# A change to a kernel

A Trainium2 kernel in raw Bass. Each change is traced through the code before it is run; then its result is given, and at the end why.

## The inputs

From the reference program:

~~~python
kernel_name = 'mk_metaformer_d4_conv_nchw512_r4_a529e8'
~~~

The reference program's inputs, by name, type and shape:

~~~text
x: float32 [4, 128, 16, 16]
L0_conv_w_top: float32 [16, 128, 1, 1]
L0_conv_b_top: float32 [16]
L0_conv_w_center: float32 [16, 128, 1, 1]
L0_conv_b_center: float32 [16]
L0_conv_w_bottom: float32 [128, 128, 3, 3]
L0_conv_b_bottom: float32 [128]
L0_conv_w_out: float32 [128, 128, 3, 3]
L0_conv_b_out: float32 [128]
L0_ffn_gate_w: float32 [1, 128, 8]
L0_ffn_experts: float32 [8, 128, 128]
L1_conv_K_w: float32 [49, 128]
L1_conv_K_b: float32 [49]
L1_conv_conv0_w: float32 [128, 128]
L1_conv_conv0_b: float32 [128]
L1_conv_ln_w: float32 [128, 7, 7]
L1_conv_ln_b: float32 [128, 7, 7]
L1_conv_conv1_w: float32 [128, 128]
L1_conv_conv1_b: float32 [128]
L1_ffn_Wg: float32 [128, 8]
L1_ffn_W1: float32 [8, 128, 512]
L1_ffn_W2: float32 [8, 512, 128]
L2_conv_w_offset: float32 [3, 1, 3]
L2_conv_w_deform: float32 [1, 1, 3]
L2_conv_b_deform: float32 [1]
L2_ffn_Wg: float32 [128, 8]
L2_ffn_W1: float32 [8, 128, 512]
L2_ffn_b1: float32 [8, 512]
L2_ffn_W2: float32 [8, 512, 128]
L2_ffn_b2: float32 [8, 128]
L3_conv_conv_w: float32 [128, 1, 1, 1]
L3_conv_scale: float32 [1]
L3_conv_wf: float32 [1]
L3_ffn_w1: float32 [8, 128, 256]
L3_ffn_b1: float32 [8, 256]
L3_ffn_w2: float32 [8, 256, 128]
L3_ffn_b2: float32 [8, 128]
L3_ffn_wg: float32 [128, 8]
L3_ffn_bg: float32 [8]
~~~

## The kernel

This version passes the check below. Parts that the changes do not touch are left out, as marked.

~~~python
from contextlib import ExitStack
import numpy as np
import concourse.bass as bass
from concourse import mybir
F32 = mybir.dt.float32
F32R = mybir.dt.float32r
BF16 = mybir.dt.bfloat16
ALU = mybir.AluOpType
ACT = mybir.ActivationFunctionType
AX = mybir.AxisListType
C = 128
B = 4
SIDE = 16
PIX = SIDE * SIDE
N = B * PIX
HALF = N // 2
# ... lines 17 to 19 left out
E = 8
# ... lines 21 to 28 left out
FREQ = (GRID * GRID - 1) // 2
QF = -(-(1 + 3 * FREQ) // C)
PARAM = {}
for _name, _cols in [
    ("b_bottom", 1), ("b_out", 1), ("b_top", 1), ("b_center", 1), ("w_top", PAB), ("w_center", PAB),
    ("gate_w", E), ("K_w", KK), ("K_b", 1), ("conv0_w", C), ("conv0_b", 1), ("ln_w", KK), ("ln_b", KK),
    ("conv1_w", C), ("conv1_b", C), ("Wg1", E), ("w_offset", 9), ("w_deform", 3), ("b_deform", 1),
    ("Wg2", E), ("L2_b1", E * 4), ("L2_b2", E), ("conv_w", C), ("scale", 1), ("wf", 1),
    ("wg3", E), ("bg3", E), ("L3_b1", E * 2), ("L3_b2", E),
]:
    PARAM[_name] = (sum(c for _, c in PARAM.values()), _cols)
PARAM_COLS = sum(c for _, c in PARAM.values())
CONST = {}
for _name, _cols in [("center", C), ("mean", C), ("eps6", 1), ("eps5", 1), ("ident", C), ("ones", C),
                     ("minus_i", 1), ("shift", 3 * C), ("base", 3 * C)]:
    CONST[_name] = (sum(c for _, c in CONST.values()), _cols)
NORM_CONSTS = CONST["ident"][0]
CONST_COLS = sum(c for _, c in CONST.values())
BLOCKS = 6
UNITS = BLOCKS * E
WIDE = 4 * E
MOE = [
    dict(layer=1, ln=3, q=4, act="Silu", router="Wg1", b1=None, b2=None),
    dict(layer=2, ln=5, q=4, act="Gelu", router="Wg2", b1="L2_b1", b2="L2_b2"),
    dict(layer=3, ln=7, q=2, act="Relu", router="wg3", b1="L3_b1", b2="L3_b2"),
]
START_CLOCK = 7
LAST_COLUMNS = (slice(0, HALF // 2), slice(HALF // 2, HALF))
SLOTS = 4
EARLY = 4
LN_EPS = ["eps6", "eps5"] * 4
SIGNALS = [
# ... lines 61 to 67 stand in the diff
    "bottom_done", "bottom_biased", "bottom_turned", "bottom_ready", "mixed", "mix_added", "mix_hi", "mix_lo",
    "out_conv_done", "x1_ready",
    "gates_done", "expert_out", "expert_kept", "sink_in", "sink_sum", "plan_turned", "plan_ready",
    "gate_ready", "gated", "gated_sum", "pool_gated", "pool_sum",
    "picked", "picked_turned", "combined", "combined_turned", "x2_ready",
    "keys_done", "key_max", "key_exp", "key_diag", "key_turned", "key_ready", "img_turned", "img_ready_act", "img_ready_dve",
    "filt_done", "filt_in", "filt0_done", "stat_in", "stat_sum", "filt_rstd_ln", "filt_rstd", "filt_act", "filt1_done", "filt1_ready",
    "img_freq", "img_freq_kept", "filt_freq", "freq_mult", "img_back", "x3_ready",
    "pooled_in", "offset_done", "pos_ready", "dist_done", "hat_ready", "deform_done", "deform_exp", "x5_ready",
    "alpha_in", "one_added", "sal_done", "sal_rectified", "sal_ready", "sal_sig", "x7_ready",
    "logits_done", "exp_in", "exp_out", "routed", "route_turned", "rows_ready",
    "w_split", "hidden_sums", "hidden", "hidden_hi_act", "hidden_lo", "part_sums", "scaled",
    "state_added", "last_sums", "last_scaled", "last_added",
]
def metaformer(nc, dram, out):
    ctx = ExitStack()
    with ctx:
        def sb(name, shape, dt=F32, scope=ctx):
            return scope.enter_context(nc.sbuf_tensor(name, shape, dt))
        s = {name: ctx.enter_context(nc.semaphore(name)) for name in SIGNALS}
        x = sb("x", [C, N])
        xn = sb("xn", [C, N])
        xh = sb("xh", [C, N], F32R)
        xl = sb("xl", [C, N], F32R)
        sq = sb("sq", [C, N])
        rstd = sb("rstd", [C, N])
        par = sb("par", [C, PARAM_COLS])
        cst = sb("cst", [C, CONST_COLS])
        quiet = sb("quiet", [C, 512], BF16)
        wa = sb("wa", [C, E, 1024])
        dft_x = sb("dft_x", [C, 2, QF * C])
        dft_k = sb("dft_k", [KK, QF * C])
# ... lines 100 to 119 left out
            wb = sb("wb", [C, E, 1024], scope=scope)
        picked = bot[0:E, :]
        with ExitStack() as scope:
            img_t = sb("img_t", [C, TT, C], scope=scope)
            key_d = sb("key_d", [KK, B, KK], scope=scope)
            keye = sb("keye", [KK, N], scope=scope)
            key_t = sb("key_t", [C, TT, KK], scope=scope)
            filt = sb("filt", [C, 4, B, KK], scope=scope)
            filt_t = sb("filt_t", [KK, B * C], scope=scope)
            img_f = sb("img_f", [C, QF, B * C], scope=scope)
            prod_f = sb("prod_f", [C, QF, B * C], scope=scope)
        with ExitStack() as scope:
            hidh = sb("hidh", [C, 2, 4, 512], F32R, scope)
            hidl = sb("hidl", [C, 2, 4, 512], F32R, scope)
            rows = sb("rows", [E, N], scope=scope)
            scores_all = sb("scores_all", [C, SLOTS, HALF], scope=scope)
            parts = sb("parts", [C, 2, HALF], scope=scope)
            pos = sb("pos", [C, 6, C], scope=scope)
            hat = sb("hat", [C, 6, C], scope=scope)
            spread = sb("spread", [C, 2, C], scope=scope)
            wh_all = sb("wh_all", [C, E, 1024], F32R, scope)
            wl_all = sb("wl_all", [C, E, 1024], F32R, scope)
        fm = sq[:, 0:HALF]
        at = [0]
        def piece(cols, rows=C):
            at[0] += cols
            assert at[0] <= 1024
            return small[0:rows, at[0] - cols:at[0]]
        mx, mx4, mxd, nmx, es, rs = piece(4), piece(1, B), piece(4, B), piece(4), piece(4), piece(4)
        plan, r8, r8b, top8 = piece(64), piece(8), piece(8), piece(8, E)
        pick_w, cnt = piece(64), piece(8)
        kmx, kbias, kes, krs = [piece(4, KK) for _ in range(4)]
# ... lines 152 to 158 stand in the diff
            return par[0:rows, at0:at0 + cols]
        def k(name, rows=C):
            at0, cols = CONST[name]
            return cst[0:rows, at0:at0 + cols]
        ident = k("ident")
        def half(t, h):
            return t[:, h * HALF:(h + 1) * HALF]
        def bank(n, rows=C, cols=512, first=0):
            return ps[0:rows, n, first:first + cols]
        def f32(t):
            return t.bitcast(F32)
        def tiles(t):
            return t.rearrange("p (t e) -> p t e", e=E)
        def over(t, n):
            return t.unsqueeze(2).to_broadcast([t.shape[0], t.shape[1], n])
        def again(t, n):
            return t.unsqueeze(1).to_broadcast([t.shape[0], n, t.shape[1]])
        def inside(t, b):
# ... lines 177 to 182 stand in the diff
            return 2 + h if n < 3 else 5 if (n, h) == (3, 1) else 7
        def work(t, n, h):
            return half(t, h) if n < 4 else t[:, 0:HALF]
        def x_ready(eng, version, h):
            if version == 0:
                eng.wait_ge(s[f"x{h}_loaded"], 16)
            elif version in (4, 6, 8):
                eng.wait_ge(s["state_added"], E * (version - 3 + h))
            else:
                eng.wait_ge(s[f"x{version}_ready"], h + 1)
        def wait_count(eng, name, value):
            if not isinstance(value, int) or value > 0:
                eng.wait_ge(s[name], value)
        def chunks(n):
            return 4 * min(n, WIDE) + 2 * max(n - WIDE, 0)
        def widths(n):
            return 4 if n < WIDE else 2
        def sums_bank(n, f):
            return f if n < WIDE else n % 2 * 2 + f
        def sums_free(n, f):
            if n <= WIDE:
                return chunks(n - 1) + f + 1 if n else 0
            return chunks(n - 2) + (2 if n == WIDE + 1 else 0) + f + 1
        def ends_half(n):
            return n % E == E - 1 and n < 4 * E
        def part_bank(n):
            return 4 + n % 2 if n < 5 * E else (4, 5, 7, 6)[n % 4]
        block = ctx.enter_context(nc.Block())
        @block.sync
        def _(sp):
            def spread_scores(k):
                m, h = divmod(k, 2)
                sp.wait_ge(s["rows_ready"], k + 1)
                sp.dma_start(dram["rows"][m][:, h * HALF:(h + 1) * HALF], half(rows, h)).then_inc(s["rows_stored"], 16)
                sp.wait_ge(s["rows_stored"], 16 * (k + 1))
                for n in range(k * E, (k + 1) * E):
# ... lines 219 to 224 left out
                    sp.dma_start(scores_all[:, slot, :], dram["rows"][m, e:e + 1, h * HALF:(h + 1) * HALF]
                                 .to_broadcast([C, HALF])).then_inc(s[f"scores{slot}_in"], 16)
            sp.dma_start(cst[:, 0:NORM_CONSTS], dram["consts"][:, 0:NORM_CONSTS]).then_inc(s["norm_consts_loaded"], 16)
            for h in range(2):
                sp.dma_start(half(x, h).rearrange("p (b n) -> p b n", b=2),
                             dram["x"][2 * h:2 * h + 2].rearrange("b c n -> c b n")).then_inc(s[f"x{h}_loaded"], 16)
            sp.dma_start(par[:], dram["params"]).then_inc(s["params_loaded"], 16)
            sp.dma_start(w33[:, 0], dram["w_bottom"]).then_inc(s["wb_loaded"], 16)
            sp.dma_start(cst[:, NORM_CONSTS:], dram["consts"][:, NORM_CONSTS:]).then_inc(s["consts_loaded"], 16)
            sp.dma_start(w33[:, 1], dram["w_out"]).then_inc(s["wo_loaded"], 16)
            sp.dma_start(we[:], dram["w_experts"]).then_inc(s["we_loaded"], 16)
            sp.dma_start(wa[:], dram["moe1"]).then_inc(s["moe1_loaded"], 16)
            sp.dma_start(dft_x[:], dram["dft_x"]).then_inc(s["dft_loaded"], 16)
            sp.dma_start(dft_k[:], dram["dft_k"]).then_inc(s["dft_loaded"], 16)
            sp.dma_start(dft_o[:], dram["dft_o"]).then_inc(s["dft_loaded"], 16)
            spread_scores(0)
            spread_scores(1)
            spread_scores(2)
            sp.wait_ge(s["w_split"], 2 * E)
            sp.dma_start(wa[:, :, 0:512], dram["moe3"]).then_inc(s["moe3_loaded"], 16)
            spread_scores(3)
            spread_scores(4)
            spread_scores(5)
            x_ready(sp, 8, 0)
            sp.dma_start(out[0:2].rearrange("b c n -> c b n"),
                         half(x, 0).rearrange("p (b n) -> p b n", b=2)).then_inc(s["stored"], 16)
            sp.wait_ge(s["last_added"], 1)
            sp.dma_start(out[2:3].rearrange("b c n -> c b n"), x[:, 2 * PIX:3 * PIX].unsqueeze(1)).then_inc(s["stored"], 16)
            x_ready(sp, 8, 1)
            sp.dma_start(out[3:4].rearrange("b c n -> c b n"), x[:, 3 * PIX:4 * PIX].unsqueeze(1)).then_inc(s["stored"], 16)
            sp.wait_ge(s["stored"], 48)
# ... lines 256 to 261 stand in the diff
                pool.tensor_copy(hi, src).then_inc(s["pool_step"], 1)
                pool.wait_ge(s["pool_step"], n)
                pool.tensor_tensor(lo, src, f32(hi), ALU.subtract).then_inc(done, 1)
            pool.wait_ge(s["wb_loaded"], 16)
            split(w33h[:, 0], w33l[:, 0], w33[:, 0], s["wb_split"], 1)
            pool.wait_ge(s["wo_loaded"], 16)
            split(w33h[:, 1], w33l[:, 1], w33[:, 1], s["wo_split"], 2)
            pool.wait_ge(s["we_loaded"], 16)
            split(weh[:], wel[:], we[:], s["we_split"], 3)
            gated = wb[:, POOL_T:TT]
            pool.wait_ge(s["expert_kept"], 2 * TT)
            pool.wait_ge(s["gate_ready"], 1)
            for t in range(POOL_T, TT):
                tile = wb[:, t, :].rearrange("p (e c) -> p e c", c=C)
                pool.tensor_tensor(tile, tile, over(gate[:, t * E:(t + 1) * E], C), ALU.mult).then_inc(s["pool_gated"], 1)
            pool.wait_ge(s["pool_gated"], TT - POOL_T)
            for i, w in enumerate((4 * C, 2 * C)):
                pool.tensor_tensor(gated[:, :, 0:w], gated[:, :, 0:w], gated[:, :, w:2 * w], ALU.add).then_inc(s["pool_sum"], 1)
                pool.wait_ge(s["pool_sum"], i + 1)
            pool.tensor_tensor(sq.rearrange("p (t c) -> p t c", c=C)[:, POOL_T:TT, :], gated[:, :, 0:C],
                               gated[:, :, C:2 * C], ALU.add).then_inc(s["pool_sum"], 1)
            def split_expert(e, w):
                pool.tensor_copy(wh_all[:, e, 0:w], wa[:, e, 0:w])
                pool.drain()
                for first in range(0, w, 512):
                    cols = slice(first, first + 512)
                    last = pool.tensor_tensor(wl_all[:, e, cols], wa[:, e, cols], f32(wh_all[:, e, cols]), ALU.subtract)
                last.then_inc(s["w_split"], 1)
            def add_part(n):
                h = n // E % 2
                if ends_half(n):
                    pool.wait_ge(s["state_added"], n + 1)
                    return
# ... lines 295 to 300 stand in the diff
                split_expert(e, 1024)
            pool.wait_ge(s["norm_lo"], 6)
            for n in range(E):
                for e in range(EARLY + 2 * n, min(EARLY + 2 * n + 2, E)):
                    split_expert(e, 1024)
                add_part(n)
# ... lines 307 to 318 stand in the diff
                add_part(n)
        @block.tensor
        def _(pe):
            def mm3(o, wh, wl, xhi, xlo, start=True, stop=True):
                pe.matmul(o, wh, xhi, start=start, stop=False)
                pe.matmul(o, wl, xhi, start=False, stop=False)
                return pe.matmul(o, wh, xlo, start=False, stop=stop)
            def center(n, h):
                x_ready(pe, n, h)
                pe.matmul(bank(center_bank(n, h)), k("center"), half(x, h), start=True, stop=True).then_inc(s["centered"], 1)
            def variance(n, h):
                pe.wait_ge(s["squared"], seq(n, h))
                pe.matmul(bank(variance_bank(n, h)), k("mean"), work(sq, n, h), start=True, stop=True).then_inc(s["variance"], 1)
            def norm(n, halves=(0, 1)):
                for h in halves:
                    center(n, h)
                for h in halves:
                    variance(n, h)
            def keep_clock(n, b):
                for _ in range(n):
                    pe.matmul(bank(b), quiet[:, 0:C], quiet[:], start=True, stop=True)
            pe.wait_ge(s["quiet_zero"], 1)
            keep_clock(START_CLOCK, 7)
            pe.wait_ge(s["norm_consts_loaded"], 16)
            norm(0)
            pe.wait_ge(s["params_loaded"], 16)
            for h in range(2):
                pe.wait_ge(s["normed"], h + 1)
                window = xp[:, 2 * h:2 * h + 2, 1:1 + SIDE, 1:1 + SIDE]
                for w, b0 in (("w_top", 0), ("w_center", 2)):
                    pe.matmul(bank(b0 + h, PAB), p(w), window, start=True, stop=True).then_inc(s["proj_done"], 1)
# ... lines 350 to 399 left out
            conv33(0, xph, xpl, s["norm_hi"], s["norm_lo"], 0, s["bottom_done"],
                   between={**{(0, 4 + b): lambda b=b: scores(b) for b in range(B)}, (1, 0): turn_max, (1, 1): spread_max,
                            (1, 3): lambda: turn_bottom(0), (1, 5): lambda: sum_exp(0), (1, 6): lambda: mix(0)})
            def gates(h):
                pe.wait_ge(s["normed"], 3 + h)
# ... lines 405 to 410 left out
            conv33(1, xph, xpl, s["mix_hi"], s["mix_lo"], 0, s["out_conv_done"],
                   between={(0, 2): lambda: turn_bottom(1), (0, 3): lambda: sum_exp(1), (0, 4): lambda: mix(1),
                            (1, 2): lambda: center(1, 0), (1, 4): lambda: variance(1, 0)})
# ... lines 414 to 416 left out
            pe.wait_ge(s["norm_hi"], 4)
            pe.wait_ge(s["norm_lo"], 4)
# ... lines 419 to 458 left out
            for h in range(2):
                pe.wait_ge(s["normed"], 5 + h)
# ... lines 461 to 523 left out
            def logits(kb):
                m, h = divmod(kb, 2)
                pe.wait_ge(s["normed"], seq(MOE[m]["ln"], h))
                if kb == 1:
                    pe.wait_ge(s["exp_in"], 1)
                for t in range(4):
                    last = pe.matmul(bank(7, cols=E, first=t * E), half(xn, h)[:, t * C:(t + 1) * C], p(MOE[m]["router"]),
                                     start=True, stop=True)
                last.then_inc(s["logits_done"], 1)
            def turn_route(kb):
                h = kb % 2
                pe.wait_ge(s["routed"], kb + 1)
                if kb == 1:
                    pe.wait_ge(s["rows_ready"], 1)
                for t in range(4):
                    last = pe.transpose(bank(6 if kb < 2 else 7, E, C, t * C), wgt[:, (4 * h + t) * E:(4 * h + t + 1) * E], ident)
                last.then_inc(s["route_turned"], 1)
            def front(n, chunks_of=None):
# ... lines 542 to 544 left out
                for f in range(q_n) if chunks_of is None else chunks_of:
                    if f == 0:
                        if e == 0:
                            pe.wait_ge(s["norm_hi"], 4 + kb + 1)
                            pe.wait_ge(s["norm_lo"], 4 + kb + 1)
# ... lines 550 to 554 left out
            def part_free(n):
                if n == 0:
                    pe.wait_ge(s["normed"], seq(3, 1))
# ... lines 558 to 607 left out
            def offsets(h):
                pe.wait_ge(s["pooled_in"], h + 1)
                pe.wait_ge(s["normed"], seq(4, h))
# ... lines 611 to 629 left out
            logits(0)
            front(0)
            logits(1)
            for n in range(E):
                first_half(n)
                second_half(n)
                if n == 0:
                    turn_route(0)
                elif n == 3:
                    turn_route(1)
            for kb in (1, 2):
                nx = kb + 1
                hh = nx % 2
                for j in range(E):
                    first_half(kb * E + j)
                    if j == 0:
                        center(4, hh)
                    elif j == 4:
                        variance(5, hh)
                    elif j == 5:
                        logits(nx)
                    elif j == 7:
                        turn_route(nx)
                    second_half(kb * E + j)
                    if j == 0:
                        if kb >= 2:
                            pe.wait_ge(s["rows_ready"], kb + 1)
                        variance(4, hh)
                    elif j == 1:
                        offsets(hh)
                    elif j == 2:
                        deform(hh)
                    elif j == 3:
                        center(5, hh)
            for j in range(E):
                first_half(3 * E + j)
# ... lines 666 to 684 stand in the diff
                    pe.wait_ge(s["rows_ready"], 5)
                    variance(6, 1)
                elif j == 4:
                    variance(7, 1)
                elif j == 5:
                    logits(5)
                elif j == 7:
                    turn_route(5)
                second_half(4 * E + j)
                if j == 0:
                    center(6, 1)
                elif j == 2:
                    saliency(1)
                elif j == 3:
                    center(7, 1)
            for j in range(E - 1):
                first_half(5 * E + j)
                second_half(5 * E + j)
            last_back()
        @block.scalar
        def _(act):
            def square(n, h):
                act.wait_ge(s["centered"], seq(n, h))
                act.activation(work(sq, n, h), bank(center_bank(n, h)), ACT.Square).then_inc(s["squared"], 1)
# ... lines 709 to 716 stand in the diff
            def norm(n, split=None):
                if n == 0:
                    act.wait_ge(s["norm_consts_loaded"], 16)
                    act.preload_act_table_set("natural_log_exp_and_others")
                if n == 1:
                    for h in range(2):
                        square(n, h)
                        inverse_root(n, h)
                        high_part(n, h)
                else:
                    for h in range(2):
                        square(n, h)
                    for h in range(2):
                        inverse_root(n, h)
            norm(0)
            for h in range(2):
                act.wait_ge(s["normed"], h + 1)
                act.activation(xph[:, 2 * h:2 * h + 2].rearrange("p b y x -> p (b y x)"),
                               xp[:, 2 * h:2 * h + 2].rearrange("p b y x -> p (b y x)"), ACT.Copy).then_inc(s["norm_hi"], 1)
            for h in range(2):
                act.wait_ge(s["proj_done"], 2 * h + 1)
                act.activation(half(top, h), bank(h, PAB), ACT.Identity, bias=p("b_top", PAB)).then_inc(s["top_ready"], 1)
            def bottom_bias(h):
                act.wait_ge(s["bottom_done"], h + 1)
                act.activation(half(bot, h), bank(4 + h), ACT.Identity, bias=p("b_bottom")).then_inc(s["bottom_biased"], 1)
            bottom_bias(0)
            for b in range(B):
                act.wait_ge(s["neg_max"], 1)
                act.activation(expo[:, b].rearrange("p j n -> p (j n)"), bank(b), ACT.Exp, bias=nmx[:, b:b + 1],
                               accum_out=es[:, b:b + 1]).then_inc(s["exp_done"], 1)
            def mix_high(h):
# ... lines 748 to 766 left out
            for b in range(B):
                if b % 2 == 0:
                    act.wait_ge(s["key_max"], b // 2 + 1)
                act.activation(keye[:, b * PIX:(b + 1) * PIX], bank(4 + b // 2, KK, PIX, b % 2 * PIX), ACT.Exp,
                               bias=kbias[:, b:b + 1], accum_out=kes[:, b:b + 1]).then_inc(s["key_exp"], 1)
# ... lines 772 to 774 left out
            for q in range(QF):
                act.wait_ge(s["img_freq"], q + 1)
                act.activation(img_f[:, q, :], bank(q % 4), ACT.Copy).then_inc(s["img_freq_kept"], 1)
                if q == 2:
                    act.wait_ge(s["stat_sum"], 2)
                    act.activation(st, bank(7, cols=B, first=B), ACT.Ln, bias=k("eps5"), scale=1.0 / (C * KK)).then_inc(s["filt_rstd_ln"], 1)
                    act.wait_ge(s["filt_rstd_ln"], 1)
                    act.activation(st, st, ACT.Exp, scale=-0.5).then_inc(s["filt_rstd"], 1)
            def hidden(n, f):
# ... lines 784 to 786 left out
                bias = p(spec["b1"])[:, e * q_n + f:e * q_n + f + 1] if spec["b1"] else 0.0
# ... lines 788 to 791 left out
                act.activation(hidh[:, n % 2, f, :], sums, func, bias=bias).then_inc(s["hidden_hi_act"], 1)
                act.activation(sums, sums, func, bias=bias).then_inc(s["hidden"], 1)
            def route_exp(kb):
                h = kb % 2
                act.wait_ge(s["exp_in"], kb + 1)
                act.activation(ew[:, 32 * h:32 * h + 32], lg2[:, 32 * h:32 * h + 32], ACT.Exp).then_inc(s["exp_out"], 1)
            def route_tanh(kb):
                h = kb % 2
                act.wait_ge(s["exp_in"], kb + 1)
                act.activation(ew[:, 32 * h:32 * h + 32], lg2[:, 32 * h:32 * h + 32], ACT.Tanh, scale=0.5).then_inc(s["exp_out"], 1)
            def hats(h, b):
                act.wait_ge(s["pos_ready"], 2 * h + b + 1)
                seg = pos[:, 3 * b:3 * b + 3, :].rearrange("p a c -> p (a c)")
                act.activation(seg, seg, ACT.Abs, bias=k("minus_i")).then_inc(s["dist_done"], 1)
                act.wait_ge(s["dist_done"], 2 * h + b + 1)
                act.activation(hat[:, 3 * b:3 * b + 3, :].rearrange("p a c -> p (a c)"), seg, ACT.Relu,
                               bias=1.0, scale=-1.0).then_inc(s["hat_ready"], 1)
            def gate_tanh(h):
                act.wait_ge(s["deform_done"], h + 1)
                act.activation(gate4[:, 2 * h:2 * h + 2], bank(6, cols=2), ACT.Tanh, bias=half_b,
                               scale=0.5).then_inc(s["deform_exp"], 1)
            def rectify(h):
                act.wait_ge(s["sal_done"], h + 1)
                act.activation(fm, bank(7), ACT.Relu).then_inc(s["sal_rectified"], 1)
            def saliency_tanh(h):
                act.wait_ge(s["sal_ready"], h + 1)
                act.activation(fm, fm, ACT.Tanh, scale=half_scale).then_inc(s["sal_sig"], 1)
            norm(3)
            for h in range(2):
                high_part(3, h)
            act.preload_act_table_set("silu_and_others")
            for n in range(E + 1):
                for f in range(4):
                    hidden(n, f)
# ... lines 826 to 853 stand in the diff
            for j in range(1, E):
                for f in range(4):
# ... lines 856 to 874 stand in the diff
            for j in range(0, E + 1):
                for f in range(2):
                    hidden(4 * E + j, f)
                    if (j, f) == (1, 1):
                        square(6, 1)
                    elif (j, f) == (2, 0):
                        inverse_root(6, 1)
                    elif (j, f) == (2, 1):
                        act.preload_act_table_set("exp_and_others")
                    elif (j, f) == (3, 0):
                        rectify(1)
                    elif (j, f) == (3, 1):
                        saliency_tanh(1)
                    elif (j, f) == (4, 1):
                        square(7, 1)
                    elif (j, f) == (5, 0):
                        act.preload_act_table_set("natural_log_exp_and_others")
                        inverse_root(7, 1)
                    elif (j, f) == (5, 1):
                        high_part(7, 1)
                    elif (j, f) == (6, 1):
                        route_exp(5)
            for n in range(5 * E + 1, UNITS):
                for f in range(2):
                    hidden(n, f)
        @block.vector
        def _(dve):
            steps = [0]
            def step(ins):
                steps[0] += 1
                ins.then_inc(s["dve_step"], 1)
                dve.wait_ge(s["dve_step"], steps[0])
            def norm(n):
# ... lines 908 to 914 stand in the diff
                    dve.tensor_tensor(xp[:, 2 * h:2 * h + 2, 1:1 + SIDE, 1:1 + SIDE],
                                      centered.rearrange("p (b y x) -> p b y x", b=2, y=SIDE),
                                      half(rstd, h).rearrange("p (b y x) -> p b y x", b=2, y=SIDE),
                                      ALU.mult).then_inc(s["normed"], 1)
                else:
                    dve.tensor_tensor(half(xn, h), centered, work(rstd, n, h), ALU.mult).then_inc(s["normed"], 1)
            def norm_low(n, h, count):
                dve.wait_ge(s["norm_hi"], count)
                dve.wait_ge(s["normed"], seq(n, h))
                dve.tensor_tensor(half(xl, h), half(xn, h), f32(half(xh, h)), ALU.subtract).then_inc(s["norm_lo"], 1)
            norm(0)
            for h in range(2):
                dve.wait_ge(s["norm_hi"], h + 1)
                dve.wait_ge(s["normed"], h + 1)
                seg = [t[:, 2 * h:2 * h + 2].rearrange("p b y x -> p (b y x)") for t in (xpl, xp, xph)]
                dve.tensor_tensor(seg[0], seg[1], f32(seg[2]), ALU.subtract).then_inc(s["norm_lo"], 1)
            dve.wait_ge(s["params_loaded"], 16)
            for h in range(2):
                dve.wait_ge(s["proj_done"], 2 * h + 2)
                dve.tensor_scalar(half(cen, h), bank(2 + h, PAB), p("b_center", PAB), None, ALU.add).then_inc(s["center_ready"], 1)
            shifts = k("shift").rearrange("p (d i) -> p d i", d=3)
            woff = p("w_offset")
            def shift_weights(j):
                step(dve.tensor_scalar(shiftw[:, j, :], shifts[:, 0, :], woff[:, 3 * j:3 * j + 1], None, ALU.mult))
                for d in range(1, 3):
                    step(dve.scalar_tensor_tensor(shiftw[:, j, :], shifts[:, d, :], woff[:, 3 * j + d:3 * j + d + 1],
                                                  shiftw[:, j, :], ALU.mult, ALU.add))
            dve.wait_ge(s["consts_loaded"], 16)
            for b in range(B):
                dve.wait_ge(s["scores_done"], b + 1)
                dve.tensor_reduce(mx[:, b:b + 1], bank(b), AX.X, ALU.max).then_inc(s["score_max"], 1)
# ... lines 946 to 970 left out
            step(dve.tensor_scalar(half_wf, p("wf"), -0.5, None, ALU.mult))
            step(dve.tensor_scalar(rest_wf, p("wf"), -0.5, 1.0, ALU.mult, ALU.add))
            step(dve.tensor_scalar(half_scale, p("scale"), 0.5, None, ALU.mult))
            step(dve.memset(pair, -BIG))
            step(dve.tensor_scalar(half_b, p("b_deform"), 0.5, None, ALU.mult))
# ... lines 976 to 1159 left out
            def pool_sums(n, h):
                dve.wait_ge(s["normed"], seq(n, h))
# ... lines 1162 to 1186 left out
            def add_rest(h):
                dve.tensor_scalar(half(x, h), half(x, h), rest_wf, None, ALU.add).then_inc(s["one_added"], 1)
# ... lines 1189 to 1191 left out
            def saliency_half(h):
                dve.wait_ge(s["sal_sig"], h + 1)
                dve.wait_ge(s["one_added"], h + 1)
                dve.scalar_tensor_tensor(half(x, h), fm, half_wf, half(x, h), ALU.mult, ALU.add).then_inc(s["x7_ready"], 1)
# ... lines 1196 to 1215 left out
            route_start(0)
            route_pick(0)
            for f in range(4):
                low(0, f)
                if f == 1:
                    route_end(0)
            for f in range(4):
                low(1, f)
                if f == 0:
                    route_start(1)
            keep_rows(0)
            route_pick(1)
            for f in range(4):
                low(2, f)
                if f == 1:
                    route_end(1)
            scale(0)
            scale(1)
            for n in range(3, E + 1):
                for f in range(4):
                    if f == 3:
                        scale(n - 1)
                    low(n, f)
                if n == 5:
                    keep_rows(1)
            for kb in (1, 2):
                nx = kb + 1
                hh = nx % 2
                for j in range(1, E + 1):
                    n = kb * E + j
                    for f in range(4):
# ... lines 1247 to 1279 stand in the diff
            for j in range(1, E + 1):
                n = 3 * E + j
                for f in range(widths(n)):
# ... lines 1283 to 1313 stand in the diff
                for f in range(2):
                    if (j, f) == (2, 1):
                        norm_half(6, 1)
                        pool_sums(6, 1)
                        saliency_inputs(1)
                    if f == 1:
                        scale(n - 1)
                    if (j, f) == (3, 1):
                        threshold(1)
                        add_rest(1)
                    elif (j, f) == (6, 1):
                        norm_low(7, 1, 4 + 6)
                    low(n, f)
                    if (j, f) == (3, 1):
                        saliency_half(1)
                    elif (j, f) == (5, 1):
                        norm_half(7, 1)
                    elif (j, f) == (6, 1):
                        route_start(5)
                        route_pick(5)
                    elif (j, f) == (7, 0):
                        route_end(5)
                    elif (j, f) == (8, 0):
                        keep_rows(5)
            low(5 * E + 1, 0)
            low(5 * E + 1, 1)
            for n in range(5 * E + 2, UNITS):
                for f in range(2):
                    low(n, f)
                scale(n - 2)
            scale(UNITS - 2)
            finish(UNITS - 1)
def constants():
    cols = {
        "center": np.eye(C) - 1.0 / C, "mean": np.full((C, C), 1.0 / C), "ident": np.eye(C), "ones": np.ones((C, C)),
# ... lines 1349 to 1414 left out
def kernel(**inputs):
# ... lines 1416 to 1424 left out
    dram["rows"] = nc.dram_tensor("rows_scratch", (len(MOE), E, N), F32, kind="Internal").ap()
# ... lines 1426 to 1429 left out
~~~

## The check

Each version is built for the chip and then run in the instruction-level simulator with its race detector on. The run must end, and the outputs must be finite and agree with the reference within bounds. A version can fail by a data race, a semaphore race, a deadlock, NaN or inf, wrong values, a read of memory that it has not written, or a refusal by the build. The simulator fills memory that was never written with NaN and refuses most reads of bytes that still belong to an earlier tile.

## Change 1, to the kernel above

~~~diff
--- before.py
+++ after.py
@@ -61,7 +61,7 @@
     "x0_loaded", "x1_loaded", "params_loaded", "norm_consts_loaded", "consts_loaded", "wb_loaded", "wo_loaded", "we_loaded", "dft_loaded", "rows_stored", "scores0_in", "scores1_in", "scores2_in", "scores3_in",
     "moe1_loaded", "moe2_loaded", "moe3_loaded", "stored",
     "borders_zero", "quiet_zero", "wb_split", "wo_split", "we_split", "pool_step",
-    "centered", "squared", "variance", "log_var", "rstd", "normed", "norm_hi", "norm_lo",
+    "centered", "squared", "variance", "log_var", "exponent", "var_kept", "root_taken", "rstd", "normed", "norm_hi", "norm_lo",
     "dve_step",
     "proj_done", "top_ready", "center_ready", "scores_done", "score_max", "max_turned", "max_diag", "max_spread",
     "neg_max", "exp_done", "exp_summed", "exp_recip",
@@ -152,7 +152,7 @@
         st = piece(4)
         pool4, wpool, gate4 = piece(4), piece(12), piece(4)
         lg, lg2, ew, oh1, oh2, wgt, rem, tops, pair, m8 = [piece(64) for _ in range(9)] + [piece(8)]
-        half_wf, rest_wf, half_b, half_scale = [piece(1) for _ in range(4)]
+        half_wf, rest_wf, half_b, half_scale, minus_half = [piece(1) for _ in range(5)]
         gate, share = oh1, oh2
         def p(name, rows=C):
             at0, cols = PARAM[name]
@@ -177,6 +177,8 @@
             return t[:, b, 1:1 + SIDE, 1:1 + SIDE]
         def seq(n, h):
             return 2 * n + h + 1 if n < 4 else 4 * (n // 2) + 2 * h + n % 2 + 1
+        def pool_roots(n, h):
+            return 2 * (n // 2 - 2) + 2 * h + n % 2 + 1
         def center_bank(n, h):
             return h if n < 3 else 4 if (n, h) == (3, 1) else 6
         def variance_bank(n, h):
@@ -256,6 +258,7 @@
         @block.gpsimd
         def _(pool):
             pool.memset(quiet[:], 0.0).then_inc(s["quiet_zero"], 1)
+            pool.memset(minus_half[:], -0.5).then_inc(s["exponent"], 1)
             pool.memset(xp[:], 0.0).then_inc(s["borders_zero"], 1)
             pool.memset(yp[:], 0.0).then_inc(s["borders_zero"], 1)
             def split(hi, lo, src, done, n):
@@ -295,6 +298,11 @@
                 wait_count(pool, "state_added", n)
                 pool.wait_ge(s["scaled"], n + 1)
                 pool.tensor_tensor(half(x, h), half(x, h), parts[:, n % 2, :], ALU.add).then_inc(s["state_added"], 1)
+            def inverse_root(n, h):
+                pool.wait_ge(s["exponent"], 1)
+                pool.wait_ge(s["var_kept"], pool_roots(n, h))
+                r = work(rstd, n, h)
+                pool.tensor_tensor(r, r, minus_half[:, 0:1].to_broadcast([C, HALF]), ALU.pow).then_inc(s["root_taken"], 1)
             pool.wait_ge(s["filt_act"], 1)
             pool.wait_ge(s["moe1_loaded"], 16)
             for e in range(EARLY):
@@ -307,12 +315,24 @@
             pool.wait_ge(s["moe2_loaded"], 16)
             for n in range(E, 2 * E):
                 add_part(n)
+                if n % E == 0:
+                    inverse_root(4, 0)
                 pool.wait_ge(s["part_sums"], n + 1)
                 split_expert(n % E, 1024)
+                if n % E == 3:
+                    inverse_root(5, 0)
             for n in range(2 * E, 3 * E):
                 add_part(n)
+                if n % E == 0:
+                    inverse_root(4, 1)
+                elif n % E == 3:
+                    inverse_root(5, 1)
             for n in range(3 * E, 4 * E):
                 add_part(n)
+                if n % E == 0:
+                    inverse_root(6, 0)
+                elif n % E == 3:
+                    inverse_root(7, 0)
                 pool.wait_ge(s["moe3_loaded"], 16)
                 split_expert(n % E, 512)
             for n in range(4 * E, UNITS - 1):
@@ -666,19 +686,19 @@
                 if j == 0:
                     center(6, 0)
                 elif j == 3:
-                    variance(7, 0)
-                elif j == 4:
-                    logits(4)
-                elif j == 6:
-                    turn_route(4)
+                    center(7, 0)
                 second_half(3 * E + j)
                 if j == 0:
                     pe.wait_ge(s["rows_ready"], 4)
                     variance(6, 0)
                 elif j == 1:
                     saliency(0)
-                elif j == 2:
-                    center(7, 0)
+                elif j == 3:
+                    variance(7, 0)
+                elif j == 4:
+                    logits(4)
+                elif j == 6:
+                    turn_route(4)
             for j in range(E):
                 first_half(4 * E + j)
                 if j == 1:
@@ -709,8 +729,12 @@
             def inverse_root(n, h):
                 act.wait_ge(s["variance"], seq(n, h))
                 act.activation(work(rstd, n, h), bank(variance_bank(n, h)), ACT.Ln, bias=k(LN_EPS[n])).then_inc(s["log_var"], 1)
-                act.wait_ge(s["log_var"], seq(n, h))
+                act.wait_ge(s["log_var"], seq(n, h) if n < 4 else seq(n, h) - pool_roots(7, 0))
                 act.activation(work(rstd, n, h), work(rstd, n, h), ACT.Exp, scale=-0.5).then_inc(s["rstd"], 1)
+            def keep_variance(n, h):
+                act.wait_ge(s["variance"], seq(n, h))
+                act.wait_ge(s["normed"], seq(n, h) - 1)
+                act.activation(work(rstd, n, h), bank(variance_bank(n, h)), ACT.Identity, bias=k(LN_EPS[n])).then_inc(s["var_kept"], 1)
             def high_part(n, h):
                 act.wait_ge(s["normed"], seq(n, h))
                 act.activation(half(xh, h), half(xn, h), ACT.Copy).then_inc(s["norm_hi"], 1)
@@ -826,28 +850,27 @@
                     if n < 2 and f == 1:
                         route_tanh(n)
             for kb in (1, 2):
-                own = "silu_and_others" if kb == 1 else "gelu_and_others"
                 hh = (kb + 1) % 2
                 for j in range(1, E + 1):
                     for f in range(4):
                         hidden(kb * E + j, f)
                         if (j, f) == (1, 1):
                             square(4, hh)
-                        elif (j, f) in ((1, 3), (5, 1)):
-                            act.preload_act_table_set("natural_log_exp_and_others")
-                            inverse_root(4 if j == 1 else 5, hh)
-                            act.preload_act_table_set(own)
-                        elif (j, f) == (2, 3):
+                        elif (j, f) == (2, 0):
+                            keep_variance(4, hh)
+                        elif (j, f) == (3, 1):
                             hats(hh, 0)
-                        elif (j, f) == (3, 0):
+                        elif (j, f) == (3, 2):
                             hats(hh, 1)
-                        elif (j, f) == (3, 1):
+                        elif (j, f) == (4, 0):
                             gate_tanh(hh)
-                        elif (j, f) == (4, 3):
+                        elif (j, f) == (5, 0):
                             square(5, hh)
                         elif (j, f) == (5, 2):
+                            keep_variance(5, hh)
+                        elif (j, f) == (6, 0):
                             high_part(5, hh)
-                        elif (j, f) == (6, 1):
+                        elif (j, f) == (7, 0):
                             route_tanh(kb + 1)
                         elif (j, f) == (7, 3) and kb == 1:
                             act.preload_act_table_set("gelu_and_others")
@@ -856,19 +879,19 @@
                     hidden(3 * E + j, f)
                     if (j, f) == (1, 1):
                         square(6, 0)
-                    elif (j, f) in ((1, 3), (4, 1)):
-                        act.preload_act_table_set("natural_log_exp_and_others")
-                        inverse_root(6 if j == 1 else 7, 0)
-                        act.preload_act_table_set("gelu_and_others")
-                    elif (j, f) == (2, 1):
+                    elif (j, f) == (2, 0):
+                        keep_variance(6, 0)
+                    elif (j, f) == (3, 0):
                         rectify(0)
-                    elif (j, f) == (2, 2):
+                    elif (j, f) == (3, 2):
                         saliency_tanh(0)
-                    elif (j, f) == (3, 3):
+                    elif (j, f) == (4, 2):
                         square(7, 0)
-                    elif (j, f) == (4, 2):
+                    elif (j, f) == (5, 0):
+                        keep_variance(7, 0)
+                    elif (j, f) == (5, 2):
                         high_part(7, 0)
-                    elif (j, f) == (5, 1):
+                    elif (j, f) == (6, 2):
                         route_tanh(4)
                     elif (j, f) == (7, 3):
                         act.preload_act_table_set("natural_log_exp_and_others")
@@ -908,7 +931,12 @@
                 for h in range(2):
                     norm_half(n, h)
             def norm_half(n, h):
-                dve.wait_ge(s["rstd"], seq(n, h))
+                if n < 4:
+                    dve.wait_ge(s["rstd"], seq(n, h))
+                elif (n, h) in ((6, 1), (7, 1)):
+                    dve.wait_ge(s["rstd"], seq(n, h) - pool_roots(7, 0))
+                else:
+                    dve.wait_ge(s["root_taken"], pool_roots(n, h))
                 centered = bank(center_bank(n, h))
                 if n == 0:
                     dve.wait_ge(s["borders_zero"], 1)
@@ -1247,33 +1275,32 @@
                         if f == 3:
                             scale(n - 1)
                         low(n, f)
-                        if (j, f) == (1, 3):
+                        if (j, f) == (2, 1):
                             norm_half(4, hh)
                             pool_sums(4, hh)
                             offset_inputs(hh)
-                        elif (j, f) == (2, 0):
+                        elif (j, f) == (2, 2):
                             deform_inputs(hh)
-                        elif (j, f) == (2, 1):
+                        elif (j, f) == (2, 3):
                             positions(hh, 0)
-                        elif (j, f) == (2, 2):
+                        elif (j, f) == (3, 0):
                             positions(hh, 1)
-                        elif (j, f) == (3, 1):
+                        elif (j, f) == (4, 0):
                             gate_half(hh)
-                        elif (j, f) == (5, 1):
+                        elif (j, f) == (5, 3):
                             norm_half(5, hh)
-                        elif (j, f) == (5, 2):
+                        elif (j, f) == (6, 1):
                             norm_low(5, hh, 4 + nx + 1)
-                        elif (j, f) == (5, 3):
+                        elif (j, f) == (6, 2):
                             route_start(nx)
-                        elif (j, f) == (6, 0):
+                        elif (j, f) == (6, 3):
                             route_pick(nx)
-                        elif (j, f) == (6, 2):
+                        elif (j, f) == (7, 1):
                             route_exps(nx)
-                        elif (j, f) == (6, 3):
+                        elif (j, f) == (7, 2):
                             route_softmax(nx)
-                        elif (j, f) == (7, 0):
                             route_two(nx)
-                        elif (j, f) == (7, 1):
+                        elif (j, f) == (7, 3):
                             route_shares(nx)
                         elif (j, f) == (8, 1):
                             keep_rows(nx)
@@ -1283,31 +1310,31 @@
                     if f == widths(n) - 1:
                         scale(n - 1)
                     low(n, f)
-                    if (j, f) == (1, 3):
+                    if (j, f) == (2, 1):
                         norm_half(6, 0)
                         pool_sums(6, 0)
                         saliency_inputs(0)
-                    elif (j, f) == (2, 0):
+                    elif (j, f) == (2, 3):
                         add_rest(0)
-                    elif (j, f) == (2, 1):
+                    elif (j, f) == (3, 1):
                         threshold(0)
-                    elif (j, f) == (2, 2):
+                    elif (j, f) == (3, 3):
                         saliency_half(0)
-                    elif (j, f) == (4, 1):
+                    elif (j, f) == (5, 1):
                         norm_half(7, 0)
-                    elif (j, f) == (4, 2):
+                    elif (j, f) == (5, 3):
                         norm_low(7, 0, 4 + 5)
-                    elif (j, f) == (4, 3):
+                    elif (j, f) == (6, 0):
                         route_start(4)
-                    elif (j, f) == (5, 0):
+                    elif (j, f) == (6, 1):
                         route_pick(4)
-                    elif (j, f) == (5, 2):
+                    elif (j, f) == (6, 3):
                         route_exps(4)
-                    elif (j, f) == (5, 3):
+                    elif (j, f) == (7, 0):
                         route_two(4)
-                    elif (j, f) == (6, 0):
+                    elif (j, f) == (7, 1):
                         route_shares(4)
-                    elif (j, f) == (7, 1):
+                    elif (j, f) == (7, 3):
                         keep_rows(4)
             for j in range(1, E + 1):
                 n = 4 * E + j
~~~

### Trace

1. Hunks in diff order.
 - SIGNALS gains `exponent`, `var_kept`, `root_taken`.
 - `minus_half` takes one column of `small`.
 - `pool_roots(n, h)` is a new counter formula.
 - gpsimd: memset of `minus_half`, increments `exponent`.
 - gpsimd: new `inverse_root` (wait `var_kept`, pow in place on `rstd`, increment `root_taken`), called for (4,0), (5,0), (4,1), (5,1), (6,0), (7,0).
 - PE: block 3 moves `center(7,0)`, `variance(7,0)`, `logits(4)`, `turn_route(4)`.
 - ACT: the `log_var` wait is rebased for n >= 4; `keep_variance` writes `rstd` from PSUM.
 - ACT: the schedules of blocks 1 to 3 use `keep_variance`, and table switches go.
 - DVE: `norm_half` picks `rstd` or `root_taken`.
 - DVE: the schedules of blocks 1 to 3 shift later.

2. Space of `small`. Before the last group: 21 (mx to rs), 88 (plan to top8), 72 (pick_w, cnt), 16, 4, 20, 584, total 805. Five single pieces give 810, below the asserted 1024. This closes.

3. Is the exponent legal and written? `pool.memset(minus_half[:], -0.5)` increments `exponent`, and the pool root waits `exponent` >= 1. The pow operates on SBUF only, so GpSimd never touches PSUM, and both inputs are fp32. The broadcast operand is [C, HALF], matching `work(rstd, n, h)` = `rstd[:, 0:512]` for n >= 4. Whether an unseen line clears `small` is not shown.

4. What do the counters really reach? By call order on ACT, `keep_variance` runs (4,0), (5,0), (4,1), (5,1), (6,0), (7,0), leaving `var_kept` at 1, 2, 3, 4, 5, 6. The pool issues the roots in the same order, so `root_taken` also goes 1 to 6.

 `pool_roots` = `2 * (n // 2 - 2) + 2 * h + n % 2 + 1`:
 - (4,0): 0+0+0+1 = 1, right.
 - (5,0): 2, right.
 - (4,1): 0+2+0+1 = 3, right.
 - (5,1): 4, right.
 - (6,0): 2+0+0+1 = 3, where 5 is the true count.
 - (7,0): 2+0+1+1 = 4, where 6 is the true count.

 For comparison, `seq` steps by `4 * (n // 2)`: 9, 10, 11, 12, 13, 14 for those six. The pool formula has a factor of 2 where each layer pair has four entries, so (6,0) repeats the value of (4,1).

5. First trips, (4,0). ACT at n=10, f=0 waits `variance` >= 9 and `normed` >= 8, then writes `rstd`. The earlier readers were layer 3, finished at `normed` 8. The pool waits `var_kept` >= 1; DVE at n=10, f=1 waits `root_taken` >= 1. The writer is covered before each reader. Can the pool block the chain? It sits after `add_part(8)`, so `state_added` is 9 while ACT advances to n=10. DVE's `scale(9)` comes only at f=3, after `norm_half(4, 0)`. No printed wait before that point needs `add_part(9)`. The front and scale bodies are left out.

6. (5,0). The pool reaches it after `add_part(11)` and `split_expert(3)`; it waits `var_kept` >= 2, incremented after `hidden(13, 2)`. `keep_variance` waits `normed` >= 9, so the read by `norm_half(4, 0)` is finished before the overwrite. DVE waits `root_taken` >= 2 at (5,3). Does PE's `variance(5, hh)` after `first_half(12)` meet `square(5)` after `hidden(13, 0)`? That turns on whether `first_half(12)` issues chunk 0 of 13; its body is left out. Layers (4,1) and (5,1) repeat this with 3 and 4, which match.

7. Middle trip, (6,0). In `for n in range(3 * E, 4 * E)` the pool does `add_part(24)`, which waits `scaled` >= 25, then `inverse_root(6, 0)`, which waits `var_kept` >= 3. The value has been 4 since block 2, so the wait holds nothing. The pow reads and writes `rstd[:, 0:512]` straight away. ACT's `keep_variance(6, 0)` at (j, f) = (2, 0) writes the same bytes after `hidden(26, 0)`, waiting `variance` >= 13 and `normed` >= 12.

 Does some other edge order these two? Pool to ACT: the root's only increment is `root_taken`, and its only waiter is DVE. DVE `norm_half(6, 0)` waits `root_taken` >= 3, already met, and that comes after ACT's keep in the schedule anyway. A later pool instruction, `add_part(25)`, raises `state_added` to 26, but `variance(6, 0)` on PE follows `center(6, 0)`, whose `x_ready` asks only for 24. ACT to pool: the last wait before the root is `scaled` >= 25, signalled by `scale(24)` at DVE n=25, f=3, which precedes `low(26, 0)`; it cannot depend on ACT work placed after `hidden(26, 0)`. So nothing joins the two writes: a data race.

8. Readers after it. `norm_half(6, 0)` reads `rstd` with `root_taken` >= 3 already at 4, so its read is also not ordered behind the pool's write for (6,0). It may take the plain variance plus eps, or the stale data. (7,0) is the same: both its waits ask 4 instead of 6.

9. Last trip, (6,1) on ACT. `inverse_root(6, 1)` does the ninth `log_var` increment: 8 from layers 0 to 3 (`seq(3,1)` = 8), plus one. It then waits `seq(6,1) - pool_roots(7,0)` = 15 - 4 = 11. The count is 9, and the next increments come from the same queue behind this wait. ACT stops for ever. `norm_half(6, 1)` likewise waits `rstd` >= 11 with 8 or 9 reached. This is a certain deadlock, but in block 4, after the race of block 3.

10. Remaining places. The table sets: `ACT.Identity` is a cheap filler that the Trainium skill's page "ScalarE: Activation LUTs" says is in every set, so `keep_variance` needs no switch. Block 3 PE: `center(7, 0)` comes at j=3 before `second_half(27)` and `variance(7, 0)` after it, while `square(7, 0)` sits after `hidden(28, 2)`; whether chunk 2 of 28 is issued by then is in left-out lines. In block 2's routing, `route_two` now follows `route_softmax` directly on the in-order DVE; their inner steps are not shown.

11. Weighing. Two faults follow from one wrong factor. The unordered pool and ACT accesses to `rstd` for (6,0) occur in block 3 on every schedule, since no edge exists; the ACT self-wait of step 9 is also certain but lies in block 4. The race should be met first, with the hang behind it. The forecast is a data race on `rstd`.

Verdict before the run: it fails with a data race (chance of passing: 2 in 100).

### Result

The version failed with a data race.

~~~text
RaceCondition: Single-core race (core 0)
WRITE(rstd) without proper synchronization with prior op WRITE(rstd) which is Pool instruction #96, but this WRITE is only synchronized with Pool instructions through #94.
Prior Instruction I-372 :  PL TensorTensor wait:S[var_kept]>=3 out=[dt.float32@rstd_set:[[1024, 128], [1, 512]]] in=[dt.float32@rstd_set:[[1024, 128], [1, 512]], dt.float32@small_set+809:[[1024, 128], [0, 512]]] op=AluOpType.pow  update:S[root_taken]++1
Current Instruction I-3018 : ACT Activation wait:S[normed]>=12 out=[dt.float32@rstd_set:[[1024, 128], [1, 512]]] in=[dt.float32@ps_set+3584:[[4096, 128], [1, 512]], dt.float32@cst_set+256:[[1283, 128], [1, 1]], 1, 0] func=ActivationFunctionType.Identity  update:S[var_kept]++1
~~~

## Trying a fix

Steps 4 and 7 found this fault. I-372 is the pool's pow for (6,0), released by `var_kept` >= 3; I-3018 is the later `keep_variance(6, 0)`, waiting `normed` >= 12. The pair factor in `pool_roots` must be 4, which also mends the waits of steps 8 and 9.

~~~diff
--- before.py
+++ after.py
@@ -179,5 +179,5 @@
             return 2 * n + h + 1 if n < 4 else 4 * (n // 2) + 2 * h + n % 2 + 1
         def pool_roots(n, h):
-            return 2 * (n // 2 - 2) + 2 * h + n % 2 + 1
+            return 4 * (n // 2 - 2) + 2 * h + n % 2 + 1
         def center_bank(n, h):
             return h if n < 3 else 4 if (n, h) == (3, 1) else 6
~~~

The six roots now wait for counts 1 to 6, so (6,0) and (7,0) follow their own `keep_variance`. On ACT, (6,1) and (7,1) ask 15 - 6 = 9 and 16 - 6 = 10, the true counts. No space is added. The pool now really waits in block 3, but DVE needs each root before `scale(25)` and `scale(28)`, so no printed cycle appears. The shifted block 3 schedule rests partly on left-out bodies, a moderate risk. Chance of passing: 87 in 100.

The patched version passed the check.

The run confirms that the factor 4 closes the race and that the rebased waits for (6,1) and (7,1) are met; the patched version was not run on a chip. The patch cures the fault and gives up no part of the change. The Pool queue now waits in block 3 for `var_kept` 5 and 6, order that the roots need. No run tested the moved PE, ACT and DVE schedules alone.

## Why change 1 failed

The rule comes from the kernel's code: the threshold of a wait must be at least the producer's running count at the increment that it stands for, and a count that can be reached without the work behind the wait. A lower one can be met by an earlier increment, and then does not order the wait behind the one that was meant.

Before the change the roots were counted by `seq`, which steps by 4 for each pair of layers: ACT wrote the logarithm, waited for its own `log_var` and took the exponential in place, and DVE waited for `rstd` at `seq(n, h)`.

A chip would be harmed (not run). The Trainium skill's page "Trainium Architecture — The Big Picture" calls unsynced concurrent access to the same memory a real hazard. If the early `pow` runs first, `norm_half(6, 0)` can take the plain variance.

The trace in hindsight. Steps 4 and 7 decided it, and step 2's total of 810 agrees with `small_set+809`, the last column taken.

One slip, in step 9: "waits `rstd` >= 11 with 8 or 9 reached". The ninth `rstd` increment is queued behind the stuck `log_var` wait, so only 8 is ever reached. The hang itself follows from the code (not run).

Steps 5, 6 and 10 rested on left-out bodies. The pass of the patched version, which keeps those schedules, settles in the simulator that they neither hang nor race. Step 3's doubt about an unseen clear of `small` is likewise settled there.

To carry over. When a change adds a counter formula for a new semaphore, list the increments in issue order and compare each wait's threshold with the running count, above all where one group of layers passes to the next. Then recheck every wait that subtracts that formula.
